# A change to a kernel

A Trainium2 kernel in Tile for eight cores. Each change is traced through the code before it is run; then its result is given, and at the end why.

## The inputs

From the reference program:

~~~python
kernel_name = 'mk_macaron_d1_jaxref_r8_ae5849'
~~~

The reference program's inputs, by name, type and shape, before any split over the cores:

~~~text
L0_attn_x: bfloat16 [1, 2048, 128]
L0_attn_Wqkv: bfloat16 [128, 384]
L0_attn_Wproj: bfloat16 [128, 128]
L0_ffn_Wqkv: bfloat16 [6, 128, 3072]
L0_ffn_q_scale: bfloat16 [6, 64]
L0_ffn_k_scale: bfloat16 [6, 64]
L0_ffn_Wo: bfloat16 [6, 1024, 128]
L0_ffn_ln_g: bfloat16 [6, 128]
L0_ffn_ln_b: bfloat16 [6, 128]
L0_ffn_W1: bfloat16 [6, 128, 682]
L0_ffn_b1: bfloat16 [6, 682]
L0_ffn_W2: bfloat16 [6, 341, 128]
L0_ffn_b2: bfloat16 [6, 128]
~~~

## The kernel

This version passes the check below. Lines that stand in the diff are not repeated here, as marked.

~~~python
import numpy as np
import ml_dtypes
import concourse.bass as bass
import concourse.tile as tile
from concourse import mybir
F32 = mybir.dt.float32
BF = mybir.dt.bfloat16
OP = mybir.AluOpType
AF = mybir.ActivationFunctionType
AX = mybir.AxisListType.X
DEPTH = 6
HALF = 341
NEG = -30000.0
SHARD = ("core_a", "core_b", "hbm")
def input_shard_spec():
    return {
        "L0_attn_x": (None, SHARD, None),
        "L0_ffn_Wo": (None, SHARD, None),
    }
def _constants():
    p = np.arange(128)
    c = {}
    c["ident"] = np.eye(128)
# ... lines 24 to 38 stand in the diff
            w = t + 2 * hf
            lsel[32 * w : 32 * w + 32, t, 64 * hf : 64 * hf + 64] = 1
    c["lsel"] = lsel.reshape(128, -1)
# ... lines 42 to 52 stand in the diff
    ls[64:, 1] = 1
    c["sums"] = ls
    sub = np.zeros((128, 4, 128))
    for j in range(4):
        sub[32 * j, j, :64] = -1
        sub[32 * j + 1, j, 64:] = -1
    c["sub"] = sub.reshape(128, -1)
    offs, cols, n = {}, [], 0
    for key, v in c.items():
        offs[key] = (n, n + v.shape[1])
# ... lines 63 to 69 stand in the diff
    for r in range(8):
        tt = 256 * r + np.arange(256)
        fr = tt[None, :] * inv_freq[:, None]
# ... lines 73 to 85 stand in the diff
    xx = np.arange(3968) - 1920
    caust = np.where(p[:, None] <= xx[None, :], 0.0, NEG)
    return const, offs, percore, caus.astype(ml_dtypes.bfloat16), caust.astype(ml_dtypes.bfloat16)
def kernel(tc, ins, outs):
    nc = tc.nc
    const_np, offs, percore_np, caus_np, caust_np = _constants()
    d_const = nc.inline_tensor(const_np)
    d_core = nc.inline_tensor(percore_np)
    d_caus = nc.inline_tensor(caus_np)
    d_caust = nc.inline_tensor(caust_np)
    pid = nc.partition_id()
    x_in = ins["L0_attn_x"]
    Wqkv, Wo = ins["L0_ffn_Wqkv"], ins["L0_ffn_Wo"]
    out = outs[0]
    import contextlib
    with contextlib.ExitStack() as es:
# ... lines 102 to 112 stand in the diff
        def C(name, n=None):
# ... lines 114 to 124 stand in the diff
        nc.scalar.dma_start(out=qrow[6:12, :], in_=ins["L0_ffn_k_scale"][:, :])
        lnrow = cst.tile([12, 128], BF, name="lnrow")
        nc.scalar.dma_start(out=lnrow[0:6, :], in_=ins["L0_ffn_ln_g"][:, :])
        nc.scalar.dma_start(out=lnrow[6:12, :], in_=ins["L0_ffn_ln_b"][:, :])
        b2row = cst.tile([DEPTH, 128], BF, name="b2row")
        nc.scalar.dma_start(out=b2row[:], in_=ins["L0_ffn_b2"][:, :])
        b1r = cst.tile([DEPTH, 2, 342], BF, name="b1r")
        nc.gpsimd.memset(b1r[:], 0.0)
        nc.scalar.dma_start(out=b1r[:, :, 0:HALF], in_=ins["L0_ffn_b1"].rearrange("l (n h) -> l n h", n=2))
        wvwo = wk.tile([128, 2176], BF, name="wvwo", tag="wqkraw", bufs=2)
        wv = wvwo[:, 0:768].rearrange("p (l d) -> p l d", l=DEPTH)
        wo = wvwo[:, 768:1536].rearrange("p (l d) -> p l d", l=DEPTH)
        nc.gpsimd.dma_start(out=wv, in_=Wqkv[:, :, bass.ds(pid * 128 + 2048, 128)].rearrange("l c d -> c l d"))
        nc.scalar.dma_start(out=wo, in_=Wo.rearrange("l d c -> d l c"))
        wqk, wqkraw, w1p, w2 = [], [], [], []
        for l in range(DEPTH):
            a = wk.tile([128, 2176], BF, name="wqkraw", bufs=2)
            nc.sync.dma_start(out=a[:, 0:2048], in_=Wqkv[l, :, 0:2048])
            wqkraw.append(a)
            wqk.append(cst.tile([128, 2, 4, 2, 4, 32], BF, name=f"wqk{l}"))
            b = cst.tile([128, 2, 342], BF, name=f"w1p{l}")
            nc.vector.memset(b[:, :, HALF:342], 0.0)
            nc.sync.dma_start(out=b[:, :, 0:HALF], in_=ins["L0_ffn_W1"][l, :, :].rearrange("c (n h) -> c n h", n=2))
            w1p.append(b)
            d = cst.tile([114, 3, 128], BF, name=f"w2_{l}")
            nc.sync.dma_start(out=d[:, 0:2, :], in_=ins["L0_ffn_W2"][l, 0:228, :].rearrange("(j p) c -> p j c", p=114))
            nc.sync.dma_start(out=d[0:113, 2, :], in_=ins["L0_ffn_W2"][l, 228:341, :])
            w2.append(d)
        wattn = cst.tile([128, 384], BF, name="wattn")
        nc.sync.dma_start(out=wattn[:], in_=ins["L0_attn_Wqkv"][:, :])
        wproj = cst.tile([128, 128], BF, name="wproj")
# ... lines 156 to 169 stand in the diff
        xgn = cst.tile([128, 8, 2, 128], BF, name="xgn")
        og = cst.tile([128, 8, 2, 128], BF, name="og")
        xs1 = [cst.tile([128, 290], BF, name=f"xs1_{i}") for i in range(2)]
        xs2 = [cst.tile([128, 258], BF, name=f"xs2_{i}") for i in range(2)]
        for i in range(2):
# ... lines 175 to 181 stand in the diff
            sem = next(sem_iter)
            cc.remote_dma_broadcast_einops(dst_ap, src, remote_sem=sem, repeat=pat)
            cc.wait_inc(sem, 16, acquire=[dst_tile[:]])
        for l in range(DEPTH):
            tp = ps.tile([128, 512], BF, name="tp", tag="sm")
            T.transpose(tp[:, 0:128], wv[:, l, :], ident)
            wvt = wk.tile([128, 128], BF, name="wvt")
            V.tensor_copy(wvt[:], tp[:, 0:128])
            mine = wk.tile([128, 2, 128], BF, name="wvo_mine", bufs=3)
            for h in range(2):
                pv = ps.tile([128, 512], F32, name="pv", tag="sm")
                T.matmul(pv[:, 0:128], lhsT=wvt[64 * h : 64 * h + 64, :], rhs=wo[64 * h : 64 * h + 64, l, :], start=True, stop=True)
                V.tensor_copy(mine[:, h, :], pv[:, 0:128])
            bcast(wvo[l][:], wvo[l], mine[:].rearrange("p h c -> p (h c)"))
        tabs = [cst.tile([128, 8, 256], BF, name=f"tab{l}") for l in range(DEPTH)]
        tq = ps.tile([128, 512], BF, name="tq", tag="sm")
        T.transpose(tq[0:64, 0:12], qrow[:], ident[0:12, 0:12])
        T.transpose(tq[:, 16:28], lnrow[:], ident[0:12, 0:12])
        qst = cst.tile([64, 12], BF, name="qst")
# ... lines 201 to 208 stand in the diff
            V.tensor_copy(
                sel4[:, p_, :, :],
                ident[0:64, 32 * p_ : 32 * p_ + 32].unsqueeze(1).broadcast_to([64, 4, 32]),
            )
            T.matmul(qrep[:, 12 * p_ : 12 * p_ + 12], lhsT=sel4[:, p_, :, :].rearrange("k r f -> k (r f)"), rhs=qst[:], start=True, stop=True)
        qsc = cst.tile([128, 2, 12], F32, name="qsc")
        V.tensor_copy(qsc[:].rearrange("p a b -> p (a b)"), qrep[:, 0:24])
        def prep_layer(l):
            e = V if l == 0 else G
            t = tabs[l]
            raw = wqkraw[l][:, 0:2048].rearrange("c (q g r p f) -> c q g r p f", q=2, g=4, r=4, p=2)
# ... lines 220 to 233 stand in the diff
                T.transpose(wt[:, 128 * j : 128 * j + 128], wattn[:, 128 * j : 128 * j + 128], ident)
            wts = cst.tile([128, 384], BF, name="wts")
            V.tensor_copy(wts[:], wt[:, 0:384])
            gp = ps.tile([128, 512], F32, name="gp", tag="sm")
            T.matmul(gp[:, 0:128], lhsT=wts[:, 0:128], rhs=wts[:, 128:256], start=True, stop=True)
            T.matmul(gp[:, 128:256], lhsT=wts[:, 256:384], rhs=wproj[:], start=True, stop=True)
            gq = cst.tile([128, 128], BF, name="gq")
            wvp = cst.tile([128, 128], BF, name="wvp")
            V.tensor_scalar(gq[:], gp[:, 0:128], 128.0**-0.5, None, OP.mult)
            V.tensor_copy(wvp[:], gp[:, 128:256])
            return gq, wvp
        def onehot(l):
            return ident[0:DEPTH, l : l + 1].broadcast_to([DEPTH, 128])
        def layernorm(src_bf, dst, n=128, gain=None):
            xc = ps.tile([128, 512], F32, name="xc", tag="sm")
            T.matmul(xc[:, 0:n], lhsT=C("center"), rhs=src_bf, start=True, stop=True)
            sq = wk.tile([128, 128], BF, name="lnsq")
            S.activation(sq[:, 0:n], xc[:, 0:n], AF.Square)
            T.matmul(xc[:, 256 : 256 + n], lhsT=C("mean"), rhs=sq[:, 0:n], start=True, stop=True)
            lnv = wk.tile([128, 128], F32, name="lnv")
            S.activation(lnv[:, 0:n], xc[:, 256 : 256 + n], AF.Ln, bias=eps[:, 0:1])
            rstd = wk.tile([128, 128], F32, name="rstd")
            S.activation(rstd[:, 0:n], lnv[:, 0:n], AF.Exp, scale=-0.5)
            if gain is None:
                V.tensor_tensor(dst, xc[:, 0:n], rstd[:, 0:n], OP.mult)
            else:
                V.scalar_tensor_tensor(dst, xc[:, 0:n], gain, rstd[:, 0:n], OP.mult, OP.mult)
        def write_shift(dst, x, off, c):
            o = off + 128 * c
            V.tensor_copy(dst[0:64, o : o + 128], x[0:64, :])
            G.tensor_copy(dst[64:128, o + 1 : o + 129], x[64:128, :])
# ... lines 265 to 370 stand in the diff
                                            )
                nm = wk.tile([128, 8], BF, name="nm")
                V.tensor_reduce(nm[:].rearrange("p (b n) -> p b n", b=2), ss[:, :, 0:256].rearrange("p b (n k) -> p b n k", n=4), AX, OP.max, negate=True)
                dm = wk.tile([128, 8, 32], BF, name="dm")
                G.tensor_tensor(dm[:], C("i32").unsqueeze(1).broadcast_to([128, 8, 32]), nm[:].unsqueeze(2).broadcast_to([128, 8, 32]), OP.mult)
                for b in range(2):
                    for t in range(2):
                        o = 256 + 128 * t
                        T.matmul(ss[:, b, o : o + 128], lhsT=C("lsel", 2)[:, t, :], rhs=dm[:, 4 * b : 4 * b + 4, :].rearrange("p n i -> p (n i)"), start=False, stop=False, skip_group_check=True)
                pe = wk.tile([128, 2, 256], BF, name="pe")
                S.activation(pe[:], ss[:, :, 256:512], AF.Exp)
                lp = ps.tile([128, 512], F32, name="lp", tag="sm")
                for j in range(4):
                    b, t = j // 2, j % 2
                    T.matmul(lp[32 * j : 32 * j + 32, 0:128], lhsT=C("sums"), rhs=pe[:, b, 128 * t : 128 * t + 128], start=True, stop=True, tile_position=(0, 32 * j))
                lnl = wk.tile([128, 128], BF, name="lnl")
                S.activation(lnl[:], lp[:, 0:128], AF.Ln)
                for j in range(4):
# ... lines 389 to 437 stand in the diff
            gate, xns = {}, {}
            for c in (1, 0):
                xn = wk.tile([128, 128], BF, name="xn")
                layernorm(xs[:, 128 * c : 128 * c + 128], xn[:], gain=lnc[:, l : l + 1])
                xns[c] = xn
            hps = {}
            for c in (1, 0):
                hp = ps2.tile([128, 2, 512], F32, name="hp", tag="ss")
# ... lines 446 to 452 stand in the diff
                gate[c] = wk.tile([114, 384], BF, name="gl")
            with tc.manual_schedule(engines={mybir.EngineType.Activation}):
                for c in (1, 0):
                    S.activation(gate[c][:], hps[c][0:114, 1, 0:384], AF.Gelu)
                S.preload_act_table_set("natural_log_exp_and_others")
            for c in (1, 0):
                hh = wk.tile([114, 3, 128], BF, name="hh")
                V.tensor_tensor(hh[:].rearrange("p j t -> p (j t)"), hps[c][0:114, 0, 0:384], gate[c][:], OP.mult)
                po = ps.tile([128, 512], F32, name="pf", tag="sm")
                for j in range(3):
                    n = 114 if j < 2 else 113
                    T.matmul(po[:, 0:128], lhsT=w2[l][0:n, j, :], rhs=hh[0:n, j, :], start=(j == 0), stop=False)
                T.matmul(po[:, 0:128], lhsT=b2row[:], rhs=onehot(l), start=False, stop=True)
                V.tensor_tensor(x_stack[c][:], po[:, 0:128], x_stack[c][:], OP.add)
                if not last:
                    write_shift(xs1[(i + 1) % 2], x_stack[c], 32, c)
        def ln_plain(dst, c):
            xb = wk.tile([128, 128], BF, name="xb")
            G.tensor_copy(xb[:], x_res[c][:])
            layernorm(xb[:], dst)
        def stack(s):
            for c in (1, 0):
                ln_plain(x_stack[c][:], c)
                write_shift(xs1[(s * DEPTH) % 2], x_stack[c], 32, c)
            for l in range(DEPTH):
                if s == 0 and l + 1 < DEPTH:
                    prep_layer(l + 1)
                i = s * DEPTH + l
                attention(i, l, xs1[i % 2])
                ffn(i, l, l == DEPTH - 1)
            for c in (1, 0):
                V.scalar_tensor_tensor(x_res[c][:], x_stack[c][:], 0.5, x_res[c][:], OP.mult, OP.add)
        xt0 = ps.tile([128, 512], BF, name="xt0", tag="sm")
        for c in range(2):
            T.transpose(xt0[:, 128 * c : 128 * c + 128], x0n[:, c, :], ident)
# ... lines 488 to 512 stand in the diff
        for t in range(2):
            mx = wk.tile([128, 2], F32, name="mx")
            for j in range(2):
                sp = ps2.tile([128, 2, 512], F32, name="sp", tag="ss")
                for b in range(2):
                    k0 = 512 * (2 * j + b)
                    T.matmul(sp[:, b, :], lhsT=ident, rhs=caus[:, k0 + 128 - 128 * t : k0 + 640 - 128 * t], start=True, stop=False)
                    T.matmul(sp[:, b, :], lhsT=qm[:, 128 * t : 128 * t + 128], rhs=xgf[:, k0 : k0 + 512], start=False, stop=True)
                V.tensor_reduce(mx[:, j : j + 1], sp[:].rearrange("p b k -> p (b k)"), AX, OP.max)
            nmx = wk.tile([128, 1], F32, name="nmx")
            V.tensor_reduce(nmx[:], mx[:], AX, OP.max, negate=True)
            dm = wk.tile([128, 128], BF, name="dmm")
            V.tensor_scalar(dm[:], ident, nmx[:, 0:1], None, OP.mult)
            dms.append(dm)
        acc = ps.tile([128, 512], F32, name="acc", tag="sm")
        lacc = ps.tile([128, 512], F32, name="lacc", tag="sm")
        for kq in range(4):
            st = ps2.tile([128, 2, 512], F32, name="st", tag="ss")
            for j in range(4):
                kt = 4 * kq + j
                dst = st[:, j // 2, 256 * (j % 2) : 256 * (j % 2) + 256]
                o = 1920 - 128 * kt
                T.matmul(dst, lhsT=ident, rhs=caust[:, o : o + 256], start=True, stop=False, skip_group_check=True)
                T.matmul(dst, lhsT=xgf[:, 128 * kt : 128 * kt + 128], rhs=qm[:], start=False, stop=False, skip_group_check=True)
                for t in range(2):
                    T.matmul(dst[:, 128 * t : 128 * t + 128], lhsT=ones_bf, rhs=dms[t][:], start=False, stop=True, skip_group_check=True)
            pm = wk3.tile([128, 4, 256], BF, name="pm", tag="ysb")
            S.activation(pm[:].rearrange("p k q -> p (k q)"), st[:].rearrange("p b q -> p (b q)"), AF.Exp)
            for j in range(4):
# ... lines 542 to 565 stand in the diff
            out=out.rearrange("o (r t p) c -> p (o r t) c", r=8, p=128),
            in_=og[:].rearrange("p r t c -> p (r t) c"),
        )
~~~

## The check

Each version is built for the chip and then run in the instruction-level simulator with its race detector on. The run must end, and the outputs must be finite and agree with the reference within bounds. A version can fail by a data race, a semaphore race, a deadlock, NaN or inf, wrong values, a read of memory that it has not written, or a refusal by the build. The simulator fills memory that was never written with NaN and refuses most reads of bytes that still belong to an earlier tile. Tile gives a tile its slot at its first write; tiles of one tag take their slots in the order in which the code first writes them, while other ready work may be reordered; a deadlock over slots is found when the kernel is built. The race detector takes semaphore waits and drains, with what follows from them, as order. Queue order serves between TensorE's matmuls and transposes, except in the row-tile case below; on another engine it does not order a compute instruction's write after an earlier compute instruction's read, whatever the distance. It also counts as data races, when nothing orders them, two engines on one PSUM bank and 32-partition quadrant, reads included; two matmuls from different row tiles of one tiling mode into one bank and quadrant; and two Pool instructions in which different Q7 cores both read or both write the same 16 partitions, the cores being counted from each operand's start partition. A wait on an engine's compute instruction covers its earlier compute instructions. Most reads of SBUF or PSUM bytes last written under another tensor's name are refused, padding included.

## Change 1, to the kernel above

~~~diff
--- before.py
+++ after.py
@@ -24,15 +24,7 @@
     c["center"] = np.eye(128) - 1.0 / 128
     c["mean"] = np.full((128, 128), 1.0 / 128)
     c["ones"] = np.ones((128, 128))
-    seln = np.zeros((128, 4, 16))
-    selb = np.zeros((128, 4, 128))
-    for qk in range(2):
-        for g in range(2):
-            for r in range(4):
-                seln[32 * r : 32 * r + 32, qk * 2 + g, qk * 8 + g * 4 + r] = 1
-                selb[qk * 8 + g * 4 + r, qk * 2 + g, 32 * r : 32 * r + 32] = 1
-    c["seln"] = seln.reshape(128, -1)
-    c["selb"] = selb.reshape(128, -1)
+    c["headsum"] = (p[:, None] // 32 == p[None, :] // 32).astype(float)
     lsel = np.zeros((128, 2, 128))
     for t in range(2):
         for hf in range(2):
@@ -42,11 +34,12 @@
     c["i32"] = (p[:, None] % 32 == np.arange(32)[None, :]).astype(float)
     t = p % 32
     k = np.arange(64)
-    c["masks"] = np.where((k[None] >= t[:, None]) & (k[None] <= t[:, None] + 32), 0.0, NEG)
+    masks = {}
+    masks["masks"] = np.where((k[None] >= t[:, None]) & (k[None] <= t[:, None] + 32), 0.0, NEG)
     i = np.arange(32)
     kk = p % 64
     mt = np.where((kk[:, None] >= i[None]) & (kk[:, None] <= i[None] + 32), 0.0, NEG)
-    c["maskt"] = np.concatenate([mt, mt], 1)
+    masks["maskt"] = mt
     ls = np.zeros((128, 32))
     ls[:64, :] = 1
     ls[:64, 1] = 0
@@ -63,7 +56,7 @@
         n += v.shape[1]
         cols.append(v)
     const = np.concatenate(cols, 1).astype(ml_dtypes.bfloat16)
-    percore = np.zeros((8, 128, 1024 + 96))
+    percore = np.zeros((8, 128, 1024 + 512))
     half = np.arange(0, 64, 2, dtype=np.float64)
     inv_freq = 1.0 / 10000.0 ** (half / 64)
     base = (half + 0.4 * 64) / (1.4 * 64)
@@ -73,13 +66,21 @@
         z = base[:, None] ** ((tt[None, :] - 1024) / 16.0)
         four = np.stack([np.cos(fr) * z, np.sin(fr) * z, np.cos(fr) / z, np.sin(fr) / z], 1)
         percore[r, :, :1024] = np.tile(four.reshape(32, 1024), (4, 1))
-        ms = c["masks"].copy()
-        m0 = c["maskt"][:, :32].copy()
-        if r == 0:
-            ms[:32, :32] = NEG
-            m0[:32] = NEG
-        percore[r, :, 1024:1088] = ms
-        percore[r, :, 1088:1120] = m0
+        full = np.zeros((128, 512))
+        for g in range(2):
+            for ch in range(2):
+                for_s = masks["masks"].copy()
+                for_t = masks["maskt"].copy()
+                if r == 0 and ch == 0:
+                    for_s[:32, :32] = NEG
+                full[:, (2 * g + ch) * 64 : (2 * g + ch) * 64 + 64] = for_s
+                for t2 in range(2):
+                    m = for_t.copy()
+                    if r == 0 and ch == 0 and t2 == 0:
+                        m[:32] = NEG
+                    o = 256 + 128 * t2 + (2 * g + ch) * 32
+                    full[:, o : o + 32] = m
+        percore[r, :, 1024:1536] = full
     percore = percore.reshape(8 * 128, -1).astype(ml_dtypes.bfloat16)
     y = np.arange(3968) - 1920
     caus = np.where(y[None, :] <= p[:, None], 0.0, NEG)
@@ -102,11 +103,11 @@
         ec = es.enter_context
         cst = ec(tc.sbuf_pool(name="cst", bufs=1))
         wk = ec(tc.sbuf_pool(name="wk", bufs=2))
-        wk3 = ec(tc.sbuf_pool(name="wk3", bufs=3))
+        wk3 = ec(tc.sbuf_pool(name="wk3", bufs=4))
         ps = ec(tc.psum_pool(name="ps", bufs=4))
         ps2 = ec(tc.psum_pool(name="ps2", bufs=2))
         V, S, G, T = nc.vector, nc.scalar, nc.gpsimd, nc.tensor
-        x0n = cst.tile([128, 2, 128], BF, name="x0n")
+        x0n = wk.tile([128, 2, 128], BF, name="x0n", tag="io", bufs=3)
         nc.sync.dma_start(out=x0n[:], in_=x_in.rearrange("o (t p) c -> p (o t) c", p=128))
         const = cst.tile(list(const_np.shape), BF, name="const")
         nc.sync.dma_start(out=const[:], in_=d_const[:, :])
@@ -114,11 +115,10 @@
             a, b = offs[name]
             v = const[:, a:b]
             return v if n is None else v.rearrange("p (n m) -> p n m", n=n)
-        core = cst.tile([128, 1120], BF, name="core")
+        core = cst.tile([128, 1536], BF, name="core")
         nc.sync.dma_start(out=core[:], in_=d_core[bass.ds(pid * 128, 128), :])
         btab = core[:, 0:1024].rearrange("p (n t) -> p n t", n=4)
-        mask_s0 = core[:, 1024:1088]
-        mask_t0 = core[:, 1088:1120]
+        mask = core[:, 1024:1536]
         ident = C("ident")
         qrow = cst.tile([12, 64], BF, name="qrow")
         nc.scalar.dma_start(out=qrow[0:6, :], in_=ins["L0_ffn_q_scale"][:, :])
@@ -156,14 +156,16 @@
         nc.sync.dma_start(out=wproj[:], in_=ins["L0_attn_Wproj"][:, :])
         eps = cst.tile([128, 1], F32, name="eps")
         G.memset(eps[:], 1e-5)
+        tiny = cst.tile([128, 1], F32, name="tiny")
+        G.memset(tiny[:], 1e-30)
         ones_bf = C("ones")
         NL = 2 * DEPTH
         rx = [cst.tile([128, 9, 34], BF, name=f"rx{i}") for i in range(DEPTH)] * 2
-        rk = [cst.tile([128, 9, 256], BF, name=f"rk{i}") for i in range(DEPTH)] * 2
+        rk = [cst.tile([128, 9, 2, 128], BF, name=f"rk{i}") for i in range(DEPTH)] * 2
         rf = [cst.tile([128, 9, 2], BF, name=f"rf{i}") for i in range(DEPTH)] * 2
         for i in range(DEPTH):
             G.memset(rx[i][:, 0, :], 0.0)
-            G.memset(rk[i][:, 0, :], 0.0)
+            G.memset(rk[i][:, 0, :, :], 0.0)
             G.memset(rf[i][:, 0, :], 0.0)
         wvo = [cst.tile([128, 8, 256], BF, name=f"wvo{l}") for l in range(DEPTH)]
         xg = cst.tile([128, 8, 256], BF, name="xg")
@@ -175,7 +177,7 @@
             G.memset(xs1[i][:, 288:290], 0.0)
             G.memset(xs2[i][:, 256:258], 0.0)
         shared = rx[:DEPTH] + rk[:DEPTH] + rf[:DEPTH] + wvo + [xg, xgn, og]
-        nsem = 3 * NL + DEPTH + 3
+        nsem = 4 * NL + DEPTH + 3
         cc = ec(tc.collective(replica_groups=[list(range(8))], shared_outs=[t[:] for t in shared], sems=nsem))
         sem_iter = iter(cc.sems)
         def bcast(dst_ap, dst_tile, src, pat="R p f -> S p R f"):
@@ -201,8 +203,10 @@
         V.tensor_copy(qst[:], tq[0:64, 0:12])
         lnc = cst.tile([128, 12], F32, name="lnc")
         V.tensor_copy(lnc[:], tq[:, 16:28])
-        lnb = cst.tile([128, 6], BF, name="lnb")
-        V.tensor_copy(lnb[:], tq[:, 22:28])
+        lnbm = cst.tile([128, DEPTH, DEPTH], BF, name="lnbm")
+        G.memset(lnbm[:], 0.0)
+        for l in range(DEPTH):
+            V.tensor_copy(lnbm[:, l, l : l + 1], tq[:, 22 + l : 23 + l])
         qrep = ps.tile([128, 512], F32, name="qrep", tag="sm")
         sel4 = cst.tile([64, 2, 4, 32], BF, name="sel4")
         for p_ in range(2):
@@ -220,14 +224,18 @@
             for qk in range(2):
                 for p_ in range(2):
                     e.tensor_copy(wqk[l][:, qk, :, p_, :, :], raw[:, qk, :, :, p_, :])
-            for p_ in range(2):
-                q = qsc[:, p_, l : l + 1]
-                k = qsc[:, p_, 6 + l : 7 + l]
-                sg = 1.0 if p_ == 0 else -1.0
-                e.tensor_scalar(t[:, p_, :], btab[:, 0, :], q, 8.0, OP.mult, OP.mult)
-                e.tensor_scalar(t[:, 2 + 1 - p_, :], btab[:, 1, :], q, 8.0 * sg, OP.mult, OP.mult)
-                e.tensor_scalar(t[:, 4 + p_, :], btab[:, 2, :], k, 1.0, OP.mult, OP.mult)
-                e.tensor_scalar(t[:, 6 + 1 - p_, :], btab[:, 3, :], k, sg, OP.mult, OP.mult)
+            for qk in range(2):
+                for p_ in range(2):
+                    sc = qsc[:, p_, 6 * qk + l : 6 * qk + l + 1]
+                    for j in range(2):
+                        f = (8.0 if qk == 0 else 1.0) * (-1.0 if j == 1 and p_ == 1 else 1.0)
+                        e.tensor_scalar(t[:, 4 * j + 2 * qk + p_, :], btab[:, 2 * qk + j, :], sc, f, OP.mult, OP.mult)
+        def prep_bias():
+            bp = ps2.tile([128, 2, 512], F32, name="bp", tag="ss")
+            for l in range(DEPTH):
+                for n in range(2):
+                    T.matmul(bp[0:DEPTH, n, 0:342], lhsT=lnbm[:, l, :], rhs=w1p[l][:, n, :], start=(l == 0), stop=(l == DEPTH - 1))
+            V.tensor_tensor(b1r[:], bp[0:DEPTH, :, 0:342], b1r[:], OP.add)
         def prep_mid():
             wt = ps.tile([128, 512], BF, name="wt", tag="sm")
             for j in range(3):
@@ -265,106 +273,88 @@
         x_stack = [cst.tile([128, 128], F32, name=f"xst{c}") for c in range(2)]
         x_res = [cst.tile([128, 128], F32, name=f"xrs{c}") for c in range(2)]
         S.preload_act_table_set("natural_log_exp_and_others")
-        def attention(i, l, xs, xsn_ps=None):
-            kk = wk.tile([128, 2, 4, 288], BF, name="kk", bufs=1)
+        def attention(i, l, xs):
             bcast(rx[i][:, 1:9, 0:33], rx[i], xs[:, 256:289])
             tab = tabs[l]
             W = wqk[l]
             xsn = wk.tile([128, 2, 2, 128], BF, name="xsn")
-            qq, ysbs = {}, {}
+            qkt, ysbs = {}, {}
             def prologue(c):
                 if c == 0:
                     V.tensor_copy(xs[:, 0:32], rx[i][:, bass.ds(pid, 1), 0:32].rearrange("p a t -> p (a t)"))
                     V.tensor_copy(xs[64:128, 32:33], rx[i][64:128, bass.ds(pid, 1), 32:33].rearrange("p a t -> p (a t)"))
-                toks = xs[:, 32 + 128 * c : 160 + 128 * c]
                 xt = ps.tile([128, 512], BF, name="xt", tag="sm")
                 for t in range(2):
                     T.transpose(xt[:, 128 * t : 128 * t + 128], xs[:, 128 * c + 32 * t : 128 * c + 32 * t + 128], ident)
                 S.activation(xsn[:, c, :, :].rearrange("p t f -> p (t f)"), xt[:, 0:256], AF.Copy)
-            def phase1(c, u):
-                toks = xs[:, 32 + 128 * c : 160 + 128 * c]
-                qk_sb, sq = [], []
+            def phase1(g):
+                u = g // 2
+                if g % 2 == 0:
+                    qkt[u] = wk.tile([128, 2, 2, 2, 288], BF, name="qkt")
+                sb = wk.tile([128, 2, 2, 256], BF, name="sb")
                 for qk in range(2):
                     pq = ps.tile([128, 512], F32, name="pq", tag="sm")
-                    for p_ in range(2):
-                        for g in range(2):
-                            o = (p_ * 2 + g) * 128
-                            T.matmul(pq[:, o : o + 128], lhsT=W[:, qk, 2 * u + g, p_, :, :].rearrange("c r f -> c (r f)"), rhs=toks, start=True, stop=True)
-                    sb = wk.tile([128, 2, 256], BF, name=f"sb{qk}")
-                    S.activation(sb[:].rearrange("p a b -> p (a b)"), pq[:], AF.Copy)
-                    s_ = wk.tile([128, 2, 256], BF, name=f"sq{qk}", tag=f"t{qk}")
-                    (V if qk == 0 else G).tensor_tensor(s_[:], sb[:], sb[:], OP.mult)
-                    qk_sb.append(sb)
-                    sq.append(s_)
-                n2 = ps.tile([128, 512], F32, name="n2", tag="sm")
-                k_ = 0
-                for qk in range(2):
-                    for p_ in range(2):
-                        for g in range(2):
-                            T.matmul(n2[0:16, 0:128], lhsT=C("seln", 4)[:, qk * 2 + g, :], rhs=sq[qk][:, p_, 128 * g : 128 * g + 128], start=(k_ == 0), stop=(k_ == 7))
-                            k_ += 1
-                n2s = wk.tile([16, 128], F32, name="n2s")
-                V.tensor_scalar(n2s[:], n2[0:16, 0:128], 1e-24, None, OP.max)
-                ln2 = wk.tile([16, 128], F32, name="ln2")
-                S.activation(ln2[:], n2s[:], AF.Ln)
-                rn = wk.tile([16, 128], BF, name="rn")
-                S.activation(rn[:], ln2[:], AF.Exp, scale=-0.5)
-                rb = ps.tile([128, 512], F32, name="rb", tag="sm")
-                for j in range(4):
-                    T.matmul(rb[:, 128 * j : 128 * j + 128], lhsT=C("selb", 4)[0:16, j, :], rhs=rn[:], start=True, stop=True)
+                    for c in (1, 0):
+                        for p_ in range(2):
+                            o = p_ * 256 + 128 * c
+                            T.matmul(
+                                pq[:, o : o + 128], lhsT=W[:, qk, g, p_, :, :].rearrange("c r f -> c (r f)"),
+                                rhs=xs[:, 32 + 128 * c : 160 + 128 * c], start=True, stop=True,
+                            )
+                    S.activation(sb[:, qk, :, :].rearrange("p a t -> p (a t)"), pq[:], AF.Copy)
+                sq = wk.tile([128, 2, 2, 256], BF, name="sq", tag="t", bufs=5)
+                V.tensor_tensor(sq[:], sb[:], sb[:], OP.mult)
+                n2 = ps.tile([128, 2, 256], F32, name="n2", tag="sm")
+                for p_ in range(2):
+                    T.matmul(n2[:], lhsT=C("headsum"), rhs=sq[:, :, p_, :], start=(p_ == 0), stop=(p_ == 1))
+                ln2 = wk.tile([128, 2, 256], F32, name="ln2", bufs=1)
+                S.activation(ln2[:], n2[:], AF.Ln, bias=tiny[:, 0:1])
                 rbs = wk.tile([128, 2, 256], BF, name="rbs")
-                S.activation(rbs[:].rearrange("p a b -> p (a b)"), rb[:], AF.Copy)
-                uu = []
-                for qk in range(2):
-                    qn = wk.tile([128, 2, 2, 128], BF, name=f"qn{qk}", tag=f"t{qk}")
-                    V.tensor_tensor(
-                        qn[:].rearrange("p a g t -> p a (g t)"), qk_sb[qk][:], rbs[:, qk, :].unsqueeze(1).broadcast_to([128, 2, 256]), OP.mult
+                S.activation(rbs[:], ln2[:], AF.Exp, scale=-0.5)
+                V.tensor_scalar(rbs[:], rbs[:], 1e12, None, OP.min)
+                qn = wk.tile([128, 2, 2, 256], BF, name="qn", tag="t", bufs=5)
+                V.tensor_tensor(qn[:], sb[:], rbs[:].unsqueeze(2).broadcast_to([128, 2, 2, 256]), OP.mult)
+                us = []
+                for j in range(2):
+                    u_ = wk.tile([128, 2, 2, 256], BF, name=f"u{j}", tag="t", bufs=5)
+                    V.tensor_tensor(u_[:].rearrange("p q a t -> p (q a t)"), qn[:].rearrange("p q a t -> p (q a t)"), tab[:, 4 * j : 4 * j + 4, :].rearrange("p n t -> p (n t)"), OP.mult)
+                    us.append(u_)
+                V.tensor_tensor(qkt[u][:, g % 2, :, :, 32:288], us[0][:], us[1][:, :, ::-1, :], OP.add)
+                if g % 2 == 1:
+                    ksend = wk.tile([128, 128], BF, name="ksend")
+                    G.tensor_copy(ksend[:].rearrange("p (g a t) -> p g a t", g=2, a=2), qkt[u][:, :, 1, :, 256:288])
+                    bcast(rk[i][:, 1:9, u, :], rk[i], ksend[:])
+            def phase2(u, rr):
+                ysb = wk3.tile([128, 2, 512], BF, name="ysb")
+                ysbs[u, rr] = ysb
+                if rr == 0:
+                    V.tensor_copy(
+                        qkt[u][:, :, 1, :, 0:32],
+                        rk[i][:, bass.ds(pid, 1), u, :].rearrange("p o (g a t) -> p (o g) a t", g=2, a=2),
                     )
-                    u0 = wk.tile([128, 2, 2, 128], BF, name=f"u0{qk}", bufs=4 if qk == 0 else 1)
-                    u1 = wk.tile([128, 2, 2, 128], BF, name=f"u1{qk}", bufs=4 if qk == 0 else 1)
-                    for j, (u_, src) in enumerate(((u0, qn[:]), (u1, qn[:, ::-1, :, :]))):
-                        tb = tab[:, 4 * qk + 2 * j : 4 * qk + 2 * j + 2, 128 * c : 128 * c + 128]
-                        V.tensor_tensor(u_[:], src, tb.unsqueeze(2).broadcast_to([128, 2, 2, 128]), OP.mult)
-                    uu.append((u0, u1))
-                V.tensor_tensor(
-                    kk[:, :, 2 * u : 2 * u + 2, 32 + 128 * c : 160 + 128 * c], uu[1][0][:], uu[1][1][:], OP.add
-                )
-                if c == 1 and u == 1:
-                    ksend = wk.tile([128, 256], BF, name="ksend", bufs=1)
-                    V.tensor_copy(ksend[:].rearrange("p (a g t) -> p a g t", a=2, g=4), kk[:, :, :, 256:288])
-                    bcast(rk[i][:, 1:9, :], rk[i], ksend[:])
-                if c == 0 and u == 0:
-                    V.tensor_copy(kk[:, :, :, 0:32], rk[i][:, bass.ds(pid, 1), :].rearrange("p o (a g t) -> p (o a) g t", a=2, g=4))
-                qq[c, u] = uu[0]
-            def phase2(c, rr):
-                ysb = wk3.tile([128, 2, 2, 256], BF, name="ysb")
-                ysbs[c, rr] = ysb
                 ss = ps2.tile([128, 2, 512], F32, name="ss")
-                ms = mask_s0 if c == 0 else C("masks")
                 for b in range(2):
-                    T.matmul(ss[:, b, 0:256].rearrange("p (n k) -> p n k", n=4), lhsT=ident, rhs=ms.unsqueeze(1).broadcast_to([128, 4, 64]), start=True, stop=False, skip_group_check=True)
-                    for t in range(2):
-                        mt = mask_t0 if (c == 0 and t == 0) else C("maskt")[:, 0:32]
-                        o = 256 + 128 * t
-                        T.matmul(ss[:, b, o : o + 128].rearrange("p (n k) -> p n k", n=4), lhsT=ident, rhs=mt.unsqueeze(1).broadcast_to([128, 4, 32]), start=False, stop=False, skip_group_check=True)
+                    T.matmul(ss[:, b, :], lhsT=ident, rhs=mask, start=True, stop=False, skip_group_check=True)
                 for kind in range(2):
-                    for g in range(4):
-                        for b in range(2):
-                            r = 2 * rr + b
-                            rows = slice(32 * r, 32 * r + 32)
-                            for a in range(2):
-                                for j in range(2):
-                                    for w in range(4):
-                                        q_ = qq[c, g // 2][j][rows, a, g % 2, 32 * w : 32 * w + 32]
-                                        k_ = kk[rows, a, g, 128 * c + 32 * w : 128 * c + 32 * w + 64]
+                    for c in (1, 0):
+                        for w in (3, 2, 1, 0):
+                            for g in range(2):
+                                for a in range(2):
+                                    for b in range(2):
+                                        r = 2 * rr + b
+                                        rows = slice(32 * r, 32 * r + 32)
+                                        t0 = 128 * c + 32 * w
+                                        q_ = qkt[u][rows, g, 0, a, 32 + t0 : 64 + t0]
+                                        k_ = qkt[u][rows, g, 1, a, t0 : t0 + 64]
                                         t, hf = w % 2, w // 2
                                         if kind == 0:
+                                            o = 64 * (2 * g + c)
                                             T.matmul(
-                                                ss[32 * w : 32 * w + 32, b, 64 * g : 64 * g + 64], lhsT=q_, rhs=k_,
+                                                ss[32 * w : 32 * w + 32, b, o : o + 64], lhsT=q_, rhs=k_,
                                                 start=False, stop=False, tile_position=(32 * r, 32 * w), skip_group_check=True,
                                             )
                                         else:
-                                            o = 256 + 128 * t + 32 * g
+                                            o = 256 + 128 * t + 32 * (2 * g + c)
                                             T.matmul(
                                                 ss[64 * hf : 64 * hf + 64, b, o : o + 32], lhsT=k_, rhs=q_,
                                                 start=False, stop=False, tile_position=(32 * r, 64 * hf), skip_group_check=True,
@@ -389,49 +379,54 @@
                     b, t = j // 2, j % 2
                     o = 256 + 128 * t
                     T.matmul(ss[:, b, o : o + 128], lhsT=C("sub", 4)[:, j, :], rhs=lnl[:], start=False, stop=True, skip_group_check=True)
-                pn = wk.tile([128, 2, 2, 128], BF, name="pn")
-                S.activation(pn[:].rearrange("p b t n -> p b (t n)"), ss[:, :, 256:512], AF.Exp)
+                pn = wk.tile([128, 2, 2, 2, 2, 32], BF, name="pn")
+                S.activation(pn[:].rearrange("p b t g c n -> p b (t g c n)"), ss[:, :, 256:512], AF.Exp)
                 for hf in range(2):
                     y = ps.tile([128, 512], F32, name="y", tag="sm")
-                    for t in range(2):
-                        T.matmul(
-                            y[:, 256 * t : 256 * t + 256].rearrange("p (b n) -> p b n", b=2),
-                            lhsT=xsn[64 * hf : 64 * hf + 64, c, t, :],
-                            rhs=pn[64 * hf : 64 * hf + 64, :, t, :],
-                            start=True, stop=True,
-                        )
-                    (S.copy if hf == 0 else V.tensor_copy)(ysb[:, hf, :, :].rearrange("p t n -> p (t n)"), y[:])
-            def finish(c):
+                    for c in range(2):
+                        for t in range(2):
+                            o = (2 * c + t) * 128
+                            T.matmul(
+                                y[:, o : o + 128].rearrange("p (b g n) -> p b g n", b=2, g=2),
+                                lhsT=xsn[64 * hf : 64 * hf + 64, c, t, :],
+                                rhs=pn[64 * hf : 64 * hf + 64, :, t, :, c, :],
+                                start=True, stop=True,
+                            )
+                    (S.copy if hf == 0 else V.tensor_copy)(ysb[:, hf, :], y[:])
+            def finish():
                 po = ps.tile([128, 512], F32, name="po", tag="sm")
                 k_ = 0
-                for rr in range(2):
-                    for b in range(2):
-                        for g in range(4):
-                            h = 4 * g + 2 * rr + b
-                            o = b * 128 + g * 32
-                            T.matmul(
-                                po[:, 0:128].rearrange("p (w i) -> p w i", w=4),
-                                lhsT=wvo[l][:, h // 2, 128 * (h % 2) : 128 * (h % 2) + 128],
-                                rhs=ysbs[c, rr][:, :, :, o : o + 32].rearrange("p f t i -> p (f t) i"),
-                                start=(k_ == 0), stop=(k_ == 15),
-                            )
-                            k_ += 1
-                V.tensor_tensor(x_stack[c][:], po[:, 0:128], x_stack[c][:], OP.add)
-                write_shift(xs2[i % 2], x_stack[c], 0, c)
-                if c == 1:
-                    bcast(rf[i][:, 1:9, 0:1], rf[i], xs2[i % 2][:, 256:257])
+                for u in range(2):
+                    for rr in range(2):
+                        for b in range(2):
+                            for g in range(2):
+                                h = 4 * (2 * u + g) + 2 * rr + b
+                                o = b * 64 + g * 32
+                                T.matmul(
+                                    po[:, 0:256].rearrange("p (w i) -> p w i", w=8),
+                                    lhsT=wvo[l][:, h // 2, 128 * (h % 2) : 128 * (h % 2) + 128],
+                                    rhs=ysbs[u, rr][:].rearrange("p f (ct k i) -> p (f ct) k i", ct=4, k=4)[:, :, 2 * b + g, :],
+                                    start=(k_ == 0), stop=(k_ == 15),
+                                )
+                                k_ += 1
+                pov = po[:, 0:256].rearrange("p (f c n) -> p f c n", f=2, c=2)
+                for c in (1, 0):
+                    xv = x_stack[c][:].rearrange("p (f n) -> p f n", f=2)
+                    V.tensor_tensor(xv, pov[:, :, c, :], xv, OP.add)
+                    write_shift(xs2[i % 2], x_stack[c], 0, c)
+                    if c == 1:
+                        bcast(rf[i][:, 1:9, 0:1], rf[i], xs2[i % 2][:, 256:257])
             prologue(1)
-            phase1(1, 0)
-            phase1(1, 1)
             prologue(0)
-            phase1(0, 0)
-            phase1(0, 1)
+            phase1(0)
+            phase1(1)
+            phase1(2)
+            phase2(0, 0)
+            phase1(3)
+            phase2(0, 1)
             phase2(1, 0)
             phase2(1, 1)
-            finish(1)
-            phase2(0, 0)
-            phase2(0, 1)
-            finish(0)
+            finish()
         def ffn(i, l, last):
             xs = xs2[i % 2]
             V.tensor_copy(xs[64:128, 0:1], rf[i][64:128, bass.ds(pid, 1), 0:1].rearrange("p a t -> p (a t)"))
@@ -446,7 +441,6 @@
                 for n in (1, 0):
                     for j in range(3):
                         T.matmul(hp[0:114, n, 128 * j : 128 * j + 128], lhsT=b1r[:, n, 114 * j : 114 * j + 114], rhs=onehot(l), start=True, stop=False)
-                        T.matmul(hp[0:114, n, 128 * j : 128 * j + 128], lhsT=w1p[l][:, n, 114 * j : 114 * j + 114], rhs=lnb[:, l : l + 1].broadcast_to([128, 128]), start=False, stop=False)
                         T.matmul(hp[0:114, n, 128 * j : 128 * j + 128], lhsT=w1p[l][:, n, 114 * j : 114 * j + 114], rhs=xns[c][:], start=False, stop=True)
                 hps[c] = hp
             for c in (1, 0):
@@ -488,25 +482,26 @@
         for c in (1, 0):
             V.tensor_copy(x_res[c][:], xt0[:, 128 * c : 128 * c + 128])
         prep_layer(0)
+        prep_bias()
         stack(0)
         caus = wk.tile([128, 2176], BF, name="caus", tag="wqkraw", bufs=2)
         caust = wk.tile([128, 2176], BF, name="caust", tag="wqkraw", bufs=2)
         nc.sync.dma_start(out=caus[:], in_=d_caus[:, bass.ds(1792 - pid * 256, 2176)])
         nc.sync.dma_start(out=caust[:], in_=d_caust[:, bass.ds(pid * 256, 2176)])
         gq, wvp = prep_mid()
-        xh = cst.tile([128, 256], BF, name="xh")
+        xh = wk.tile([128, 256], BF, name="xh", tag="io", bufs=3)
         for c in (1, 0):
             ln_plain(xh[:, 128 * c : 128 * c + 128], c)
         bcast(xg[:], xg, xh[:])
         tp = ps.tile([128, 512], BF, name="tpm", tag="sm")
         for c in range(2):
             T.transpose(tp[:, 128 * c : 128 * c + 128], xh[:, 128 * c : 128 * c + 128], ident)
-        xhn = cst.tile([128, 256], BF, name="xhn")
+        xhn = wk.tile([128, 256], BF, name="xhn", tag="io", bufs=3)
         V.tensor_copy(xhn[:], tp[:, 0:256])
         bcast(xgn[:].rearrange("p r a b -> p r (a b)"), xgn, xhn[:])
         qp = ps.tile([128, 512], F32, name="qp", tag="sm")
         T.matmul(qp[:, 0:256], lhsT=gq[:], rhs=xh[:], start=True, stop=True)
-        qm = cst.tile([128, 256], BF, name="qm")
+        qm = wk.tile([128, 256], BF, name="qm", tag="io", bufs=3)
         V.tensor_copy(qm[:], qp[:, 0:256])
         xgf = xg[:].rearrange("p r t -> p (r t)")
         dms = []
@@ -542,24 +537,23 @@
                 kt = 4 * kq + j
                 T.matmul(acc[:, 0:256], lhsT=xgn[:, kt // 2, kt % 2, :], rhs=pm[:, j, :], start=(kt == 0), stop=(kt == 15))
                 T.matmul(lacc[:, 0:256], lhsT=ones_bf, rhs=pm[:, j, :], start=(kt == 0), stop=(kt == 15))
-        lnm = cst.tile([128, 256], F32, name="lnm")
-        S.activation(lnm[:], lacc[:, 0:256], AF.Ln)
-        rlm = cst.tile([128, 256], F32, name="rlm")
-        S.activation(rlm[:], lnm[:], AF.Exp, scale=-1.0)
-        ym = cst.tile([128, 256], BF, name="ym")
-        V.tensor_tensor(ym[:], acc[:, 0:256], rlm[:], OP.mult)
+        lnrl = wk.tile([128, 2, 256], F32, name="lnrl", tag="ln2", bufs=1)
+        S.activation(lnrl[:, 0, :], lacc[:, 0:256], AF.Ln)
+        S.activation(lnrl[:, 1, :], lnrl[:, 0, :], AF.Exp, scale=-1.0)
+        ym = wk.tile([128, 256], BF, name="ym", tag="io", bufs=3)
+        V.tensor_tensor(ym[:], acc[:, 0:256], lnrl[:, 1, :], OP.mult)
         om = ps.tile([128, 512], F32, name="om", tag="sm")
         T.matmul(om[:, 0:256], lhsT=wvp[:], rhs=ym[:], start=True, stop=True)
         for c in (1, 0):
             V.tensor_tensor(x_res[c][:], om[:, 128 * c : 128 * c + 128], x_res[c][:], OP.add)
         stack(1)
-        xo = cst.tile([128, 256], BF, name="xo")
+        xo = wk.tile([128, 256], BF, name="xo", tag="io", bufs=3)
         for c in (1, 0):
             V.tensor_copy(xo[:, 128 * c : 128 * c + 128], x_res[c][:])
         to = ps.tile([128, 512], BF, name="to", tag="sm")
         for c in range(2):
             T.transpose(to[:, 128 * c : 128 * c + 128], xo[:, 128 * c : 128 * c + 128], ident)
-        xon = cst.tile([128, 256], BF, name="xon")
+        xon = wk.tile([128, 256], BF, name="xon", tag="io", bufs=3)
         V.tensor_copy(xon[:], to[:, 0:256])
         bcast(og[:].rearrange("p r a b -> p r (a b)"), og, xon[:])
         nc.sync.dma_start(
~~~

### Trace

1. Hunks in order.
 - Constants: `seln`/`selb` give way to `headsum`; `masks`/`maskt` leave `const`; `percore` grows to 1536 columns.
 - Pools: `wk3` bufs 3→4; `x0n`, `xh`, `xhn`, `qm`, `ym`, `xo`, `xon` move to `wk` tag `io`, bufs 3.
 - `core` is 1536 wide with one `mask`; `tiny` is new; `rk` becomes [128,9,2,128]; `nsem` becomes `4 * NL + DEPTH + 3`.
 - `lnb` becomes `lnbm`; the `tab` order changes; `prep_bias` is new (tag `ss`).
 - Attention loops over g and u with both chunks at once: `qkt`, `sb`, tag `t` bufs 5, `n2`, `ln2`, `rbs`, `ksend`, `pn`, `ysb`, `finish`.
 - ffn drops one matmul; the middle uses `lnrl` under tag `ln2`.

2. Names. `C("seln")`, `C("selb")`, `C("masks")`, `C("maskt")`, `mask_s0`, `mask_t0` and `lnb` lose every printed use. The constant loop uses `ch` and `t2`, so dict `c` is not overwritten.

3. Mask layout. The score side puts block (g,c) at column 64·(2g+c), at most 192+64=256. The transposed side uses 256+128t+32·(2g+c), at most 384+96+32=512. `full` uses the same two formulas. For r=0, ch=0, rows 0–31 lose keys 0–31 on the score side, and at t2=0 rows 0–31 are masked on the other, which is w=0 with its halo. One 512-column fp32 matmul fills one bank exactly, and its start flag leaves every bit set for the later `start=False` matmuls.

4. Semaphores. Each layer sends rx, rk u=0, rk u=1 and rf: 4·12=48. With 6 `wvo` and xg, xgn, og the total is 57 = 48+6+3. Each gets its own semaphore, so no two sends share one.

5. rk. Could the u=1 arrival touch bytes being read for u=0? The destination is `rk[i][:, 1:9, u, :]`, disjoint by u, and each read of `bass.ds(pid, 1), u` follows its own wait. Slot 0, which pid 0 reads, comes from `G.memset(rk[i][:, 0, :, :], 0.0)`. The merge `(o g)` has o stride 256 against g extent 128, but o has size 1; the `rx` copy merges 34 against 32 the same way. Reuse in stack 1 follows the xg exchange, which depends on every core finishing stack 0.

6. Rotary. `t[4j+2qk+p_]` holds `btab[2qk+j]` times scale, with minus at j=1, p_=1. `us[0][a] + us[1][1-a]` gives a=0: q0·cos − q1·sin; a=1: q1·cos + q0·sin. The removed code had slot 3 positive and slot 2 negative: the same sums. The reversed operand has three free dims, as did the removed `tb` broadcast.

7. Norm. `n2` is [128,2,256] fp32, 2 KiB, one bank; two matmuls over p_ accumulate sums within each 32-partition head block, already broadcast to all rows. `Ln(n2+1e-30)` is finite even at zero; Exp then gives at most about 1e15, cut to 1e12. `tiny` is memset before use and Tile orders it.

8. qkt bytes. `32:288` is written for q and k at each g; the q columns 0:32 stay unwritten. Reads: q at 32+t0 to 64+t0, first t0=0 gives 32:64, a middle t0=96 gives 128:160, last t0=224 gives 256:288. k reads t0 to t0+64: 0:64, 96:160, 224:288. The k halo 0:32 is copied at rr=0 before the matmuls. The unwritten q halo is never read.

9. Row tiles. Do two row tiles meet in one bank? r=2rr+b, so bank b of one `ss` sees only row tile 32r in both kinds; rr changes the tile, and slot reuse waits for the readers. In `y`, each hf has its own tile. The Trainium skill's PSUM page makes different row tiles of one tiling mode in one bank × quadrant a hazard between TensorE writes, and these keep to separate banks.

10. Output order. `y` columns are (c,t,b,g,n); `ysb` splits into ct=4, k=(b,g), i. `f` stride 512 equals 4·128, so `(f ct)` merges. `po` is then (f,c,t,i) over 256 columns; `pov[:, :, c, :]` against `x_stack` as (f,n) gives token 64f+32t+i, which is 32w+i for w=2f+t. `h` runs over all 16 heads, k_ from 0 to 15.

11. Slots. `ysb`: four tiles live until `finish`, four slots; `pm` shares the same size. Tag `t`: sq, qn, u0, u1 are four per g, and each is freed by a later V op. `io`: qm reuses x0n's slot, ym xh's, xo xhn's, xon qm's, all after their last reads. `lnrl` has ln2's 2048 bytes. Space: roughly 30.6 KB added against 32.9 KB removed.

12. Engines. `ksend` is now a Pool copy from partition 0, SBUF to SBUF; V writes its source and a DMA reads its result. `bp` is evacuated by V with a single PSUM input, legal by the PSUM page.

13. prep_bias. `lnbm[:, l, m]` is nonzero only at m=l, so row l gets lnb_l·W1_l; the two groups sit in separate banks. Column 341 is zeroed on both sides. This replaces the removed ffn matmul.

14. Does `prep_bias` close a cycle? It reads `w1p[5]`, whose DMA stands on sync after `wqkraw[5]`, which needs the slot released by `prep_layer(3)`, coded after ffn(0) to ffn(1). If sync and Pool both stayed in code order, ffn(0)'s need of b1r would close a loop. However `w1p[5]` is a bufs=1 `cst` tile with no slot to await; that DMA is ready work and may pass a blocked `wqkraw`. `prep_layer(2)` and (3) depend only on raw weights and `qsc`. The loop does not bind.

15. Forecast. No certain fault is found. The riskiest new access is the matmul read of all six `w1p` before stack(0), closed by `b = cst.tile([128, 2, 342], BF, name=f"w1p{l}")`, which gives each its own memory. A slot deadlock is the remaining possibility; a pass is expected.

Verdict before the run: it passes the check (chance of passing: 78 in 100).

### Result

The version passed the check.

## Why change 1 passed

A near version read memory that it had not written, or went out of bounds:

~~~text
concourse.bass_interp.WorkerFailure: Worker process crashed during simulation: 1 (exit code 1), 2 (exit code 1), 3 (exit code 1), 4 (exit code 1), 5 (exit code 1), 6 (exit code 1), 7 (exit code 1), 8 (exit code 1)
Worker 1 raised RuntimeError: Attempt to read data for sbuf tensor xs1_0_247 (id: 69) accessed memory that's partially uninitialized
(The other workers' errors are in this exception's `raised`, and on stderr.)
~~~

From that version to this one:

~~~diff
--- before.py
+++ after.py
@@ -418,6 +418,6 @@
                         bcast(rf[i][:, 1:9, 0:1], rf[i], xs2[i % 2][:, 256:257])
             prologue(1)
+            prologue(0)
             phase1(0)
-            prologue(0)
             phase1(1)
             phase1(2)
~~~

The easiest break is the shifted token at the left edge of chunk 0. For c=0 and `off` 32, `write_shift` fills rows 0–63 of columns 32:160 but, with `dst[64:128, o + 1 : o + 129]`, rows 64–127 of columns 33:161. Column 32 of rows 64–127 is left to the neighbour's halo, and only `V.tensor_copy(xs[64:128, 32:33], ...)` in `prologue(0)` writes it. The printed memset of `xs1` covers columns 288:290 alone.

`phase1` now multiplies both chunks, and at c=0 its `rhs=xs[:, 32 + 128 * c : 160 + 128 * c]` is 32:160, which includes that column. The passing order puts `prologue(0)` ahead of `phase1(0)`, so Tile sees write, then read, and makes the matmul wait.

The near version calls `phase1(0)` first. In the first layer that read precedes any write of those 64 elements, and the message names a partially uninitialized read of `xs1_0`, the tile used at i=0. The rule comes from the check: most reads of unwritten memory are refused, this matmul's among them. Code order decides, because Tile derives dependencies from it. Before the change, c=0 was also read only after `prologue(0)`.

On a chip. No chip run of this version is shown, and a pass in the simulator leaves that open.

The trace in hindsight. The forecast was right, but no step examined `prologue(0)` against the new two-chunk `phase1`; step 15 named `w1p` as the riskiest read instead. Step 8 checked `qkt` bytes, not the `xs` columns feeding them.

Step 11 is false in "each is freed by a later V op": `sq` is last read by the TensorE matmuls into `n2`; only `qn`, `u0` and `u1` end in V ops. Its space figures recount, about 30.6 KB against 32.9 KB. Step 4's 57 semaphores and step 8's last range 224:288 also recount.

Step 14 is inexact in "depend only on raw weights and `qsc`": `prep_layer` also reads `btab`, a part of `core` that one early DMA loads. It rested on a guess about how far the scheduler moves a DMA past a blocked one. The result settles that slot doubt: the build found no deadlock.

To carry over. When a loop is widened so that one matmul group reads several chunks, list the columns and partition rows each read covers and check that the halo copy filling the last of them stands earlier in the code.
